# Multi-query attention with layer norms, followed by a top-2 expert feed-forward

A Trainium2 kernel in raw Bass, and a series of changes to it. Each change is traced through the code, then its result is given.

`attention_schedule` sorts all steps of the attention part into one list by slot and order, and every engine walks that list and issues its own share of each step. The tensor engine writes scores, transposes and projections into PSUM banks; the scalar engine does exponentials and copies, the vector engine maxima, reciprocals and normalisation, and GPSIMD the weight splits and most row sums. Operands of the larger products are split into a high and a low fp32r part, so that three matmuls approximate an fp32 product. Small rings such as `qh`, `prob`, `psums`, `raw`, `ao`, `rowmax` and `mrow` are reused, and counting semaphores, raised by the producing instruction and waited for by the next engine, order each reuse. A second block then runs the experts over the token groups.

## The inputs

The reference program's inputs, by name, type and shape:

~~~text
L0_attn_x: float32 [4, 512, 128]
L0_attn_ln1_g: float32 [128]
L0_attn_ln1_b: float32 [128]
L0_attn_Wq: float32 [128, 1024]
L0_attn_Wkv: float32 [128, 128]
L0_attn_Wo: float32 [1024, 128]
L0_attn_ln2_g: float32 [128]
L0_attn_ln2_b: float32 [128]
L0_ffn_gate_w: float32 [8, 128]
L0_ffn_gate_up_w: float32 [8, 1024, 128]
L0_ffn_down_w: float32 [8, 128, 512]
~~~

## The kernel

This version passes the check below. Parts that the changes do not touch are left out, as marked.

~~~python
from contextlib import ExitStack
import concourse.bass as bass
from concourse import mybir
F32 = mybir.dt.float32
F32R = mybir.dt.float32r
ALU = mybir.AluOpType
ACT = mybir.ActivationFunctionType
AX_X = mybir.AxisListType.X
P = 128
HEADS = 16
DH = 64
EPS = 1e-5
UH = 8
UP = UH // 2
JT = 4
TOP_K = 2
Q_SLOTS = 6
SUM_SLOTS = 6
RAW_SLOTS = 5
def attention_schedule(units):
    slots, lead = UH * JT, MAX_LEAD
    placed = []
    def place(slot, order, kind, u, a):
        placed.append((slot, order, (kind, u, a)))
    for n, kind in enumerate(IN_STEPS):
        place(FIRST_V_AT if kind in ("V", "VC") else -1000 + n, 4, kind, 0, 0)
        for b in range(1, units // 2):
            place(2 * slots * (b - 1) + IN_AT[n] + (LATER if b == 1 else 0), 4, kind, b, 0)
    for n, kind in enumerate(AFTER_STEPS):
        for b in range(units // 2 - 1):
            at = AFTER_AT if b < units // 2 - 2 else LATE_AFTER_AT
            place(2 * slots * (b + 1) + at[n], 4, kind, b, 0)
    for pair in range(units * UP):
        u, p = divmod(pair, UP)
        at = (-30, -13, *FIRST_Q_AT)[pair] if pair < 4 else 8 * pair - 19 - lead
        place(at, 3, "Q", u, p)
        place(at + 1, 3, "QHI", u, p)
        place(at + 1, 4, "QLO", u, p)
        for jt in range(JT):
            place(8 * pair + PV_AT[jt], 2, "PV", u, p * JT + jt)
        place(8 * pair + PV_AT[-1] + 1, 1, "RAW", u, p)
    for n in range(units * UP * JT):
        u, a = divmod(n, UP * JT)
        place(2 * n, 0, "EXP", u, a)
        place(FIRST_MAX_AT[n] if n < len(FIRST_MAX_AT) else 2 * n - 16 - lead, 1, "MAX", u, a)
    for n, (head, _) in enumerate(shifts(units)):
        place(FIRST_SHIFT_AT[n] if n < 2 else JT * head - lead + 1, 3, "SHIFT", n, 0)
    for u in range(units):
        after = slots * (u + 1)
        if u < units - 1:
            place(after + SUM_AT[0], 2.3, "SUM", u, 0)
            place(after + SUM_AT[1], 2.3, "SUM", u, 1)
            place(after + RECIP_AT[4], 5, "RSPLIT", u, 0)
            for c in range(UP):
                place(after + RECIP_AT[c], 5, "RECIP", u, c)
                place(after + NORM_AT[c], 5, "NORM", u, c)
                place(after + OUT_AT[c], 2.6, "OUT", u, c)
        else:
            for half, start in enumerate((after + HALF_AT[0], after + HALF_AT[1])):
                place(start, 6, "SUM", u, half)
                for c in range(4):
                    place(start + 1 + c, 6, "RECIP", u, 4 * half + c)
                place(start + 5, 6, "RSPLIT", u, half)
                for c in range(2):
                    pair = 2 * half + c
                    place(start + 6 + c, 8, "NORM", u, pair)
                    place(max(start + 8 + c, after + HALF_AT[1]), 9, "OUT", u, pair)
    for b in range(units // 2 - 1):
        place(slots * units + XSPLIT_AT[b], 9, "XSPLIT", b, 0)
    place(slots * units - 16, 9, "WSPLIT", 0, 0)
    return [step for _, _, step in sorted(placed, key=lambda entry: entry[:2])]
MAX_LEAD = 6
IN_STEPS = ("STAT0", "APPLY0", "XT", "XL", "K", "KL", "V", "VC")
IN_AT = (5, 14, 18, 18, 21, 22, 25, 26)
AFTER_AT = (29, 30, 33, 43, 51, 52, 54, 54, 55, 57, 58, 60, 62)
LATE_AFTER_AT = (29, 30, 33, 41, 44, 46, 47, 48, 49, 50, 52, 54, 56)
EXPERT_AFTER_AT = (0, 0, 2, 5, 7, 9, 10, 10, 10, 12, 12, 14, 16)
PV_AT = (3, 5, 7, 9)
FIRST_MAX_AT = (-15, -13, -11, -9, -7, -5, 0, 1, 2, 3, 4, 5, 6, 7, 8, 9)
NORM_AT = (15, 17, 20, 23)
OUT_AT = (19, 21, 25, 27)
RECIP_AT = (8, 9, 10, 12, 13)
SUM_AT = (-7, 7)
HALF_AT = (-9, 0)
XSPLIT_AT = (-15, -9, -9)
FIRST_Q_AT = (-3, 3)
FIRST_SHIFT_AT = (-6, 2)
FIRST_V_AT = 1
LATER = 8
VECTOR_HEADS = (3, 5, 7)
def shifts(units):
    return [(0, 2), (2, 2)] + [(head, 4) for head in range(4, units * UH, 4)]
def expert_groups(experts, batches):
    last = batches - 1
    first = [(0, g) for g in range(last)] + [(1, g) for g in range(last - 1)]
    first += [(0, last), (1, last - 1), (1, last)]
    return first + [(e, g) for e in range(2, experts) for g in range(batches)]
AFTER_STEPS = ("YT", "YSTAT", "YADD", "XSTAT", "XNORM", "X3T", "LOGIT", "CHOOSE0", "CHOOSE1", "CHOOSE2",
               "CHOOSE3", "CHOOSE4", "ROWS")
def kernel_body(nc, x, ln1_g, ln1_b, wq, wkv, wo, ln2_g, ln2_b, gate_wT, gate_upT, downT,
                              eye, head_rows, sum_rows, low_parts, lower, out):
    NB, S, D = x.shape
    T = NB * S
    TPB = S // P
    E = gate_wT.shape[1]
    F = gate_upT.shape[2] // 2
    FC = F // P
    UNITS = NB * HEADS // UH
    PAIRS = HEADS // 2
    SCALE = float(DH) ** -0.5
    assert D == P and S == 4 * P and JT == TPB and UNITS == 2 * NB
    x_t = x.rearrange("b (t p) d -> b p t d", p=P)
    out_t = out.rearrange("b (t p) d -> b p t d", p=P)
    combine_rows = nc.dram_tensor("combine_rows", [E, T], F32).ap()
    LB = NB - 1
    steps = attention_schedule(UNITS)
    shift_heads = shifts(UNITS)
    first_heads = [head for head, _ in shift_heads]
    shift_of = [n for n, (_, heads) in enumerate(shift_heads) for _ in range(heads // 2)]
    groups = expert_groups(E, NB)
    last_unit = UNITS - 1
    with ExitStack() as whole:
        def sb(stack, name, shape, dt=F32):
            return stack.enter_context(nc.sbuf_tensor(name, shape, dt))
        def ps(stack, name, shape):
            return stack.enter_context(nc.psum_tensor(name, shape, F32))
        def sem(name):
            return whole.enter_context(nc.semaphore(name))
        ident = sb(whole, "ident", [P, P])
        minus_half = sb(whole, "minus_half", [P, TPB])
        stats = sb(whole, "stats", [P, TPB, 6])
        moments = sb(whole, "moments", [P, TPB, 2])
        var_eps = sb(whole, "var_eps", [P, TPB])
        rstd = sb(whole, "rstd", [P, TPB])
        neg_mean = sb(whole, "neg_mean", [P, TPB])
        offset = sb(whole, "offset", [P, TPB])
        x1 = sb(whole, "x1", [P, NB * TPB, P])
        yT = sb(whole, "yT", [P, S])
        z = sb(whole, "z", [P, TPB, P])
        x3 = sb(whole, "x3", [P, TPB, P])
        x3T = sb(whole, "x3T", [P, T])
        g2 = sb(whole, "g2", [P, P])
        b2 = sb(whole, "b2", [P, P])
        gw = sb(whole, "gw", [P, E])
        tri = sb(whole, "tri", [P, E, E])
        most = sb(whole, "most", [P, TPB])
# ... lines 147 to 156 left out
        xl = sb(whole, "xl", [P, 2, S], F32R)
        wqh = sb(whole, "wqh", [P, HEADS * DH], F32R)
        wql = sb(whole, "wql", [P, HEADS * DH], F32R)
        qh = sb(whole, "qh", [P, Q_SLOTS, S], F32R)
        ql = sb(whole, "ql", [P, Q_SLOTS, S], F32R)
        x3_low = sb(whole, "x3_low", [P, T], F32R)
        wguh, wgul = [wqh], [wql]
        wdnh, wdnl = ([part[:, 0, :].rearrange("p (c n) -> p c n", n=P)] for part in (xh, xl))
        assert (UNITS * UP - 2) % Q_SLOTS == 0 and 2 * F == HEADS * DH and (NB - 1) % 2 == 1
        cb = qh[:, 2:6, :].bitcast(F32)
        x3h = ql[:, 2:6, :].rearrange("p g s -> p (g s)")
# ... lines 168 to 199 left out
        def link(dve, ins):
            ins.then_inc(dve_own, 1)
            count["dve"] += 1
            dve.wait_ge(dve_own, count["dve"])
        def link_pool(pool, ins):
            ins.then_inc(pool_own, 1)
            count["pool"] += 1
            pool.wait_ge(pool_own, count["pool"])
# ... lines 208 to 210 left out
        def ln_moments(dve, tile):
            if count["ln_dve"]:
                dve.wait_ge(ln_rstd, count["ln_dve"])
            count["ln_dve"] += 1
            for t in range(TPB):
                last = nc.vector.bn_stats(stats[:, t, :], tile[:, t, :])
            link(dve, last)
            for t in range(TPB):
                last = nc.vector.bn_aggr(moments[:, t, :], stats[:, t, :])
            last.then_inc(ln_stats, 1)
        def ln_rsqrt(pool, twice=False):
            scale, add = (1.0 + EPS, EPS * EPS) if twice else (1.0, EPS)
            count["ln_pool"] += 1
            pool.wait_ge(ln_stats, count["ln_pool"])
            if count["ln_pool"] >= 2:
                pool.wait_ge(*applied[count["ln_pool"] - 2])
            nc.gpsimd.tensor_scalar(neg_mean[:, :], moments[:, :, 0], -1.0, 1.0, ALU.mult, ALU.mult)
            link_pool(pool, nc.gpsimd.tensor_scalar(var_eps[:, :], moments[:, :, 1], scale, add, ALU.mult, ALU.add))
            link_pool(pool, nc.gpsimd.tensor_tensor(rstd[:, :], var_eps[:, :], minus_half[:, :], ALU.pow))
            nc.gpsimd.tensor_tensor(offset[:, :], neg_mean[:, :], rstd[:, :], ALU.mult).then_inc(ln_rstd, 1)
        def ln_apply(act, dst, src):
            count["ln"] += 1
            act.wait_ge(ln_rstd, count["ln"])
            for t in range(TPB):
                last = nc.scalar.activation(dst[:, t, :], src[:, t, :], ACT.Identity, bias=offset[:, t:t + 1],
                                            scale=rstd[:, t:t + 1])
            return last
        def after_bank_read(kind, b):
            return {"YT": (z_ready, b + 1), "X3T": (x3T_ready, b + 1), "LOGIT": (logit_less, b + 1),
                    "ROWS": (combT_ready, b + 1)}[kind]
        def after_tensor(pe, kind, b, bank):
            if kind == "YT":
                pe.wait_ge(y_ready, b + 1)
                for t in range(TPB):
                    last = nc.tensor.transpose(bank[:, t * P:(t + 1) * P], yT[:, t * P:(t + 1) * P], ident[:, :])
                last.then_inc(y_turned, 1)
            if kind == "X3T":
                pe.wait_ge(x3_ready, b + 1)
                for t in range(TPB):
                    last = nc.tensor.transpose(bank[:, t * P:(t + 1) * P], x3[:, t, :], ident[:, :])
                last.then_inc(x3_turned, 1)
            if kind == "LOGIT":
# ... lines 253 to 339 left out
        def load_expert(sp, e):
            sp.dma_start(wgu_raw[:, e % 2, :], gate_upT[e]).then_inc(gu_in[e % 2], 16)
            sp.dma_start(wdn_raw[:, e % 2, :, :],
                         downT[e].rearrange("(c p) n -> p c n", p=P)).then_inc(dn_in[e % 2], 16)
        def load_combine(sp, k):
            e, g = groups[k]
            sp.dma_start(cb[:, k % 4, :],
                         combine_rows[e, g * S:(g + 1) * S].partition_broadcast(P)).then_inc(cb_in[k % 4], 16)
        def x_high(act, g):
            nc.scalar.activation(x3h[:, g * S:(g + 1) * S], x3T[:, g * S:(g + 1) * S], ACT.Copy).then_inc(x3h_ready, 1)
        def x_low(dve, g):
            dve.wait_ge(x3h_ready, g + 1)
            nc.vector.tensor_tensor(x3l[:, g * S:(g + 1) * S], x3T[:, g * S:(g + 1) * S],
                                    x3h[:, g * S:(g + 1) * S].bitcast(F32), ALU.subtract).then_inc(x3l_ready, 1)
        def split_weights(pool, e):
            for raw_in, raw_ap, high, low in ((gu_in, wgu_raw[:, e % 2, :], wguh[e % 2][:, :], wgul[e % 2][:, :]),
                                              (dn_in, wdn_raw[:, e % 2, :, :], wdnh[e % 2][:, :, :],
                                               wdnl[e % 2][:, :, :])):
                pool.wait_ge(raw_in[e % 2], 16 * (e // 2 + 1))
                link_pool(pool, nc.gpsimd.tensor_scalar(high, raw_ap, 1.0, 1.0, ALU.mult, ALU.mult))
                nc.gpsimd.tensor_tensor(low, raw_ap, high.bitcast(F32), ALU.subtract).then_inc(w_split, 1)
        def after_sync(sp, kind, b):
            if kind == "ROWS":
                sp.wait_ge(combT_ready, b + 1)
                sp.dma_start(combine_rows[:, b * S:(b + 1) * S], combT[:, :]).then_inc(rows_out, 16)
        with ExitStack() as att:
# ... lines 366 to 406 left out
            (wkv_in, wq_in, wo_in, rows_set, wkv_split, wq_split, headsel_set,
             x_turned, xnT_sb, xh_ready, xl_ready, k_mm, kh_ready, kl_ready, v_mm, v_ready,
             q_mm, q_hi, q_lo, max_mm, max_done, shift_mm, mrow_ready, score_mm, exp_done,
             pv_mm, raw_ready, prob_folded, head_sum, sum_mm, recip_done, norm_mm, ao_ready,
             out_mm) = [sem(n) for n in names]
            def vector_sums(head):
                return head // UH == last_unit and head % UH in VECTOR_HEADS
            gpsimd_heads = [h for h in range(UNITS * UH) if not vector_sums(h)]
            vector_heads = [h for h in range(UNITS * UH) if vector_sums(h)]
            vec_sum = sem("vec_sum")
            def sums_done(eng, heads):
                eng.wait_ge(head_sum, sum(h < heads for h in gpsimd_heads))
                if any(h < heads for h in vector_heads):
                    eng.wait_ge(vec_sum, sum(h < heads for h in vector_heads))
            def recips(u, pair):
                return u + 1 + (u == last_unit and pair >= 2)
            def k_bank(b):
                return pv_ps if b == 0 else q_ps
            block = att.enter_context(nc.Block())
            @block.sync
            def _(sp):
                sp.dma_start(x1[:, 0:TPB, :], x_t[0]).then_inc(x1_in[0], 16)
                for dst, src in ((ident[:, :], eye), (gcol[:, :], ln1_g.rearrange("(p o) -> p o", o=1)),
                                 (bcol[:, :], ln1_b.rearrange("(p o) -> p o", o=1)),
                                 (hs_raw, head_rows), (sumsel[:, :, :], sum_rows), (low_rows[:, :], low_parts)):
                    sp.dma_start(dst, src).then_inc(consts_in, 16)
                sp.dma_start(wk_raw[:, 0:DH], wkv[:, 0:DH]).then_inc(wkv_in, 16)
                sp.dma_start(wk_raw[:, DH:P], wkv[:, 0:DH]).then_inc(wkv_in, 16)
                sp.dma_start(wv_raw, wkv[:, DH:2 * DH]).then_inc(wkv_in, 16)
                sp.dma_start(wq_raw, wq).then_inc(wq_in, 16)
                sp.dma_start(wof[:, :, :], wo.rearrange("(c p) n -> p c n", p=P)).then_inc(wo_in, 16)
# ... lines 438 to 442 left out
                for kind, u, a in steps:
                    if kind in AFTER_STEPS:
                        after_sync(sp, kind, u)
                    if kind == "V" and u == NB - 1:
                        for e in range(2):
                            load_expert(sp, e)
# ... lines 449 to 453 left out
            def _(pool):
                nc.gpsimd.memset(minus_half[:, :], -0.5).then_inc(half_set, 1)
                pool.wait_ge(half_set, 1)
                def split(raw_ap, high, low, done):
                    link_pool(pool, nc.gpsimd.tensor_scalar(high, raw_ap, 1.0, 1.0, ALU.mult, ALU.mult))
                    nc.gpsimd.tensor_tensor(low, raw_ap, high.bitcast(F32), ALU.subtract).then_inc(done, 1)
                for kind, u, a in steps:
                    if kind == "STAT0":
                        ln_rsqrt(pool, twice=True)
                    if kind == "STAT0" and u == 0:
                        pool.wait_ge(wkv_in, 48)
                        split(wk_raw, wkh[:, :], wkl[:, :], wkv_split)
                        split(wv_raw, wvh[:, :], wvl[:, :], wkv_split)
                        pool.wait_ge(wq_in, 16)
                        for c in range(2):
                            half = slice(c * S, (c + 1) * S)
                            split(wq_raw[:, half], wqh[:, half], wql[:, half], wq_split)
                    if kind == "Q" and u == 0 and a == 0:
                        pool.wait_ge(consts_in, 96)
                        nc.gpsimd.tensor_scalar(headsel[:, :, :], hs_raw, 1.0, 1.0, ALU.mult,
                                                ALU.mult).then_inc(headsel_set, 1)
                    if kind == "EXP" and a % JT == JT - 1:
                        pair = u * UP + a // JT
                        for head in (2 * pair, 2 * pair + 1):
                            if vector_sums(head):
                                continue
                            done = gpsimd_heads.index(head)
                            pool.wait_ge(exp_done, (pair + 1) * JT)
                            if done >= 1:
                                pool.wait_ge(head_sum, done)
                            nc.gpsimd.tensor_tensor(fold[:, :, :], prob[:, head % 4, 0:2, :],
                                                    prob[:, head % 4, 2:4, :], ALU.add).then_inc(prob_folded, 1)
                            pool.wait_ge(prob_folded, done + 1)
                            if head >= SUM_SLOTS:
                                pool.wait_ge(sum_mm, (head - SUM_SLOTS) // 4 + 1)
                            nc.gpsimd.tensor_tensor(psums[:, head % SUM_SLOTS, :], fold[:, 0, :], fold[:, 1, :],
                                                    ALU.add).then_inc(head_sum, 1)
                    if kind == "XL" and u >= 1:
                        pool.wait_ge(xh_ready, u + 1)
                        nc.gpsimd.tensor_tensor(xl[:, u % 2, :], xnT[:, :], xh[:, u % 2, :].bitcast(F32),
# ... lines 494 to 500 left out
            def _(dve):
                nc.vector.memset(rowmax[:, :, :, :], 0.0)
                dve.wait_ge(consts_in, 96)
                for row in range(2):
                    last = nc.vector.tensor_tensor(pick_row[:, row, :], ident[:, row:row + 1].broadcast_to([P, P]),
                                                   ident[:, DH + row:DH + row + 1].broadcast_to([P, P]), ALU.add)
                last.then_inc(rows_set, 1)
                for kind, u, a in steps:
                    b = u
                    if kind == "STAT0":
                        dve.wait_ge(x1_in[b], 16)
                        ln_moments(dve, x1[:, b * TPB:(b + 1) * TPB, :])
                    if kind == "XT":
                        dve.wait_ge(x_turned, b + 1)
                        if b == 0:
                            dve.wait_ge(consts_in, 96)
                        else:
                            dve.wait_ge(xh_ready, b)
                            dve.wait_ge(xl_ready, b)
                        nc.vector.tensor_scalar(xnT[:, :], q_ps[:, :], gcol[:, :], bcol[:, :], ALU.mult,
                                                ALU.add).then_inc(xnT_sb, 1)
                    if kind == "XL" and b == 0:
                        dve.wait_ge(xh_ready, 1)
                        nc.vector.tensor_tensor(xl[:, 0, :], xnT[:, :], xh[:, 0, :].bitcast(F32),
                                                ALU.subtract).then_inc(xl_ready, 1)
                    if kind == "KL":
                        dve.wait_ge(kh_ready, b + 1)
                        nc.vector.tensor_tensor(klo[:, b % 2, :], k_bank(b)[:, :], khh[:, b % 2, :].bitcast(F32),
                                                ALU.subtract).then_inc(kl_ready, 1)
                    if kind == "QLO":
                        k = u * UP + a
                        dve.wait_ge(q_hi, k + 1)
                        nc.vector.tensor_tensor(ql[:, k % Q_SLOTS, :], q_ps[:, :], qh[:, k % Q_SLOTS, :].bitcast(F32),
                                                ALU.subtract).then_inc(q_lo, 1)
                    if kind == "MAX":
                        k = u * UP * JT + a
                        pair, it = divmod(k, JT)
                        shift = shift_of[pair]
                        dve.wait_ge(max_mm, k + 1)
                        if k == 0:
                            dve.wait_ge(rows_set, 1)
                        if 2 * pair in first_heads and it == 0 and shift >= 2:
                            dve.wait_ge(shift_mm, shift - 1)
                        heads = rowmax[:, shift % 2, it, :].rearrange("p (h c) -> p h c", c=DH)
                        nc.vector.tensor_reduce(heads[:, :, pair % 2], max_ps[:, :, :], AX_X, ALU.max).then_inc(max_done, 1)
                    if kind == "EXP" and a % JT == JT - 1 and vector_sums(u * UH + 2 * (a // JT) + 1):
                        head = u * UH + 2 * (a // JT) + 1
                        dve.wait_ge(exp_done, (u * UP + a // JT + 1) * JT)
                        dve.wait_ge(sum_mm, (head - SUM_SLOTS) // 4 + 1)
                        nc.vector.tensor_reduce(psums[:, head % SUM_SLOTS, :],
                                                prob[:, head % 4, :, :].rearrange("p j s -> p s j"), AX_X,
                                                ALU.add).then_inc(vec_sum, 1)
                    if kind == "RECIP":
                        half, n = divmod(a, 4)
                        quarter = slice(n * P, (n + 1) * P)
                        if n == 0:
                            dve.wait_ge(sum_mm, 2 * u + half + 1 if u == last_unit else 2 * (u + 1))
                        last = nc.vector.reciprocal(rinv[:, quarter], sum_ps[:, quarter])
                        if n == 3:
                            link(dve, last)
                    if kind == "RSPLIT":
                        if u >= 1:
                            dve.wait_ge(norm_mm, u * UP + 2 * a)
                        link(dve, nc.vector.tensor_copy(rih[:, :], rinv[:, :]))
                        nc.vector.scalar_tensor_tensor(out=rhl[:, :], in0=rih[:, :].bitcast(F32),
                                                       scalar=low_rows[:, 0:1], in1=rinv[:, :], op0=ALU.mult,
                                                       op1=ALU.add).then_inc(recip_done, 1)
                    if kind == "NORM":
                        k = u * UP + a
                        dve.wait_ge(norm_mm, k + 1)
                        dve.wait_ge(raw_ready, k + 1)
                        if k >= 2:
# ... lines 573 to 577 left out
                    if kind in AFTER_STEPS:
                        after_vector(dve, kind, b, q_ps)
            @block.scalar
            def _(act):
                for kind, u, a in steps:
# ... lines 583 to 595 left out
                    if kind == "VC":
                        act.wait_ge(v_mm, b + 1)
                        nc.scalar.activation(v[:, b % 2, :, :], q_ps[:, 0:TPB * DH].rearrange("p (t d) -> p t d", d=DH),
                                             ACT.Copy).then_inc(v_ready, 1)
                    if kind == "SHIFT":
                        act.wait_ge(shift_mm, u + 1)
                        if u >= 2:
                            head, heads = shift_heads[u - 2]
                            act.wait_ge(score_mm, (head + heads) // 2 * JT)
                        nc.scalar.activation(mrow[:, u % 2, :], q_ps[:, :], ACT.Copy,
                                             scale=-1.0).then_inc(mrow_ready, 1)
                    if kind == "QHI":
                        k = u * UP + a
                        act.wait_ge(q_mm, k + 1)
                        if k >= Q_SLOTS:
                            act.wait_ge(score_mm, (k + 1 - Q_SLOTS) * JT)
                        nc.scalar.activation(qh[:, k % Q_SLOTS, :], q_ps[:, :], ACT.Copy).then_inc(q_hi, 1)
                    if kind == "EXP":
                        k = u * UP * JT + a
                        pair, jt = divmod(k, JT)
                        act.wait_ge(score_mm, k + 1)
                        if k == 0:
                            act.wait_ge(wkv_split, 2)
                            act.wait_ge(wq_split, 2)
                            act.wait_ge(headsel_set, 1)
                        elif pair >= 2 and jt == 0:
                            act.wait_ge(pv_mm, pair - 1)
                            for head in (2 * pair - 4, 2 * pair - 3):
                                if vector_sums(head):
                                    act.wait_ge(vec_sum, vector_heads.index(head) + 1)
                                else:
                                    act.wait_ge(prob_folded, gpsimd_heads.index(head) + 1)
                        two = slice(2 * (pair % 2), 2 * (pair % 2) + 2)
                        nc.scalar.activation(prob[:, two, jt, :], s_ps[:, :, :], ACT.Exp,
                                             scale=SCALE).then_inc(exp_done, 1)
                    if kind == "RAW":
                        k = u * UP + a
                        act.wait_ge(pv_mm, k + 1)
                        if k >= RAW_SLOTS:
                            act.wait_ge(ao_ready, k - RAW_SLOTS + 1)
                        nc.scalar.activation(raw[:, k % RAW_SLOTS, :], pv_ps[:, :], ACT.Copy).then_inc(raw_ready, 1)
                    if kind == "OUT" and (u * UP + a) % PAIRS == PAIRS - 1:
                        b = (u * UP + a) // PAIRS
                        act.wait_ge(out_mm, PAIRS * (b + 1))
# ... lines 640 to 646 left out
                    if kind in AFTER_STEPS:
                        after_scalar(act, kind, b, q_ps)
            @block.tensor
            def _(pe):
                def product(dst, wh, wl, mh, ml, start, stop):
                    nc.tensor.matmul(dst, wh, mh, start=start, stop=False, skip_group_check=True)
                    nc.tensor.matmul(dst, wl, mh, start=False, stop=False, skip_group_check=True)
                    return nc.tensor.matmul(dst, wh, ml, start=False, stop=stop, skip_group_check=True)
                def bank_read(kind, u, a):
                    if kind in AFTER_STEPS:
                        return after_bank_read(kind, u)
                    return {"XT": (xnT_sb, u + 1), "K": (kl_ready, u + 1), "V": (v_ready, u + 1),
                            "Q": (q_lo, u * UP + a + 1), "SHIFT": (mrow_ready, u + 1)}[kind]
                pe.wait_ge(consts_in, 96)
                in_bank = None
                for kind, u, a in steps:
                    b = u // 2
                    if kind in ("XT", "K", "V", "Q", "SHIFT", "YT", "X3T", "LOGIT", "ROWS") and (kind, u) != ("K", 0):
                        if in_bank:
                            pe.wait_ge(*bank_read(*in_bank))
                        in_bank = (kind, u, a)
                    if kind == "XT":
                        pe.wait_ge(xn_ready, u + 1)
                        for t in range(TPB):
                            last = nc.tensor.transpose(q_ps[:, t * P:(t + 1) * P], xn[:, t, :], ident[:, :])
                        last.then_inc(x_turned, 1)
                    if kind == "K":
# ... lines 674 to 678 left out
                    if kind == "V":
                        for t in range(TPB):
                            tile = slice(t * P, (t + 1) * P)
                            last = product(q_ps[:, t * DH:(t + 1) * DH], xh[:, u % 2, tile], xl[:, u % 2, tile],
                                           wvh[:, :], wvl[:, :], t == 0, t == TPB - 1)
                        last.then_inc(v_mm, 1)
                    if kind == "Q":
                        c = (u * UP + a) % PAIRS
                        if u == 0 and a == 0:
                            pe.wait_ge(wq_split, 2)
                            pe.wait_ge(xl_ready, 1)
                        wcols = slice(c * P, (c + 1) * P)
                        product(q_ps[:, :], wqh[:, wcols], wql[:, wcols], xh[:, b % 2, :], xl[:, b % 2, :],
                                True, True).then_inc(q_mm, 1)
                    if kind == "MAX":
                        k = u * UP * JT + a
                        pair, it = divmod(k, JT)
                        if it == 0:
                            pe.wait_ge(q_hi, pair + 1)
                        if k >= 1:
                            pe.wait_ge(max_done, k)
                        for hd in range(2):
                            rows = slice(DH * hd, DH * hd + DH)
                            last = nc.tensor.matmul(max_ps[:, hd, :], qh[rows, pair % Q_SLOTS, it * P:(it + 1) * P],
                                                    khh[rows, b % 2, :], start=True, stop=True)
                        last.then_inc(max_mm, 1)
                    if kind == "SHIFT":
                        head, heads = shift_heads[u]
                        pe.wait_ge(max_done, (head + heads) // 2 * JT)
                        for t in range(TPB):
                            last = nc.tensor.transpose(q_ps[:, t * P:(t + 1) * P], rowmax[:, u % 2, t, :],
                                                       ident[:, :])
                        last.then_inc(shift_mm, 1)
                    if kind == "EXP":
                        k = u * UP * JT + a
                        pair, jt = divmod(k, JT)
                        if a == 0 and u % 2 == 0:
                            pe.wait_ge(kl_ready, b + 1)
                        if jt == 0:
                            pe.wait_ge(q_lo, pair + 1)
                        if jt == 0 and 2 * pair in first_heads:
                            pe.wait_ge(mrow_ready, first_heads.index(2 * pair) + 1)
                        if k >= 1:
                            pe.wait_ge(exp_done, k)
                        keys = slice(jt * P, (jt + 1) * P)
                        slot = pair % Q_SLOTS
                        shift = shift_of[pair]
                        halves = [slice(DH * hd, DH * hd + DH) for hd in range(2)]
                        for hd, rows in enumerate(halves):
                            nc.tensor.matmul(s_ps[:, hd, :], khh[rows, b % 2, keys], qh[rows, slot, :],
                                             start=True, stop=False, skip_group_check=True)
                        for hd, rows in enumerate(halves):
                            nc.tensor.matmul(s_ps[:, hd, :], khh[rows, b % 2, keys], ql[rows, slot, :],
                                             start=False, stop=False, skip_group_check=True)
                        for hd, rows in enumerate(halves):
                            nc.tensor.matmul(s_ps[:, hd, :], klo[rows, b % 2, keys], qh[rows, slot, :],
                                             start=False, stop=False, skip_group_check=True)
                        for hd, rows in enumerate(halves):
                            last = nc.tensor.matmul(s_ps[:, hd, :], pick_row[rows, pair % 2, :],
                                                    mrow[rows, shift % 2, :], start=False, stop=True,
                                                    skip_group_check=True)
                        last.then_inc(score_mm, 1)
                    if kind == "PV":
                        pair, jt = divmod(a, JT)
                        k = u * UP + pair
                        pe.wait_ge(exp_done, k * JT + jt + 1)
                        if a == 0:
                            pe.wait_ge(v_ready, b + 1)
                        if jt == 0 and k >= 1:
                            pe.wait_ge(raw_ready, k)
                        for hd in range(2):
                            head = 2 * k + hd
                            last = nc.tensor.matmul(pv_ps[DH * hd:DH * hd + DH, :], v[:, b % 2, jt, :],
                                                    prob[:, head % 4, jt, :], start=(jt == 0),
                                                    stop=(jt == JT - 1))
                        if jt == JT - 1:
                            last.then_inc(pv_mm, 1)
                    if kind == "SUM":
                        k = 2 * u + a
                        sums_done(pe, 4 * (k + 1))
                        if a == 0 and u >= 1:
                            pe.wait_ge(ao_ready, u * UP)
                        if a == 1 and u == last_unit:
                            pe.wait_ge(ao_ready, u * UP + 2)
                        for i in range(4):
                            last = nc.tensor.matmul(sum_ps[32 * i:32 * i + 32, :],
                                                    sumsel[:, 2 if u == last_unit else a, :],
                                                    psums[:, (4 * k + i) % SUM_SLOTS, :],
# ... lines 767 to 769 left out
                    if kind == "NORM":
                        k = u * UP + a
                        pe.wait_ge(recip_done, recips(u, a))
                        if k >= 1:
                            pe.wait_ge(ao_ready, k)
                        nc.tensor.matmul(sum_ps[:, :], headsel[:, a, :], rhl[:, :], start=True,
                                         stop=True).then_inc(norm_mm, 1)
                    if kind == "OUT":
                        k = u * UP + a
                        c = k % PAIRS
                        pe.wait_ge(ao_ready, k + 1)
                        if k == 0:
                            pe.wait_ge(wo_in, 16)
                        if c == 0 and b >= 1:
                            pe.wait_ge(y_ready, b)
                        nc.tensor.matmul(y_ps[:, :], wof[:, c, :], ao[:, k % 2, :], start=c == 0,
                                         stop=c == PAIRS - 1).then_inc(out_mm, 1)
                    if kind in AFTER_STEPS:
                        after_tensor(pe, kind, u, q_ps)
        with ExitStack() as moe:
            for kept, name, shape in ((wguh, "wguh1", [P, 2 * F]), (wgul, "wgul1", [P, 2 * F]),
# ... lines 791 to 809 left out
            GROUPS = NB
            KS = E * GROUPS
            NS = KS * FC
            LAST_AFTER_AT = dict(zip(AFTER_STEPS, EXPERT_AFTER_AT))
            SPLIT_LAST_AT = 11
            SPLIT_WEIGHTS_AT = {6: 1, 26: 2}
            SPLIT_WEIGHTS_AT.update({((e - 1) * GROUPS + 1) * FC + 2: e for e in range(3, E)})
            DOWN_LAG = 3
            def scale_at(k):
                return k * FC - (2 if k == groups.index((0, LB)) else 6 if k >= 2 else 4)
            def after_steps(n):
                return [kind for kind in AFTER_STEPS if LAST_AFTER_AT[kind] == n]
            def down_done(eng, n):
                eng.wait_ge(down_mm, n + 1)
            block2 = moe.enter_context(nc.Block())
            @block2.sync
            def _(sp):
                def weights(e):
                    sp.wait_ge(w_split, 2 * (e - 1))
                    load_expert(sp, e)
                def combine(k):
                    sp.wait_ge(xe_ready, k - 3)
                    load_combine(sp, k)
# ... lines 833 to 838 left out
                for k in range(first_of_last, KS):
                    combine(k)
                    if k % GROUPS == 0 and 3 <= k // GROUPS + 1 < E:
                        weights(k // GROUPS + 1)
                for b in range(NB):
# ... lines 844 to 848 left out
                def split_scaled(k):
                    pool.wait_ge(xe_ready, k + 1)
                    if k >= 2:
                        pool.wait_ge(up_mm, (k - 1) * FC)
                    nc.gpsimd.tensor_scalar(xeh[:, k % 2, :], xe[:, k % 2, :], 1.0, 1.0, ALU.mult,
                                            ALU.mult).then_inc(xeh_ready, 1)
                    pool.wait_ge(xeh_ready, k + 1)
                    nc.gpsimd.tensor_tensor(xel[:, k % 2, :], xe[:, k % 2, :], xeh[:, k % 2, :].bitcast(F32),
                                            ALU.subtract).then_inc(xel_ready, 1)
# ... lines 858 to 871 left out
                def scale_x(k):
                    e, g = groups[k]
                    dve.wait_ge(cb_in[k % 4], 16 * (k // 4 + 1))
                    if g == LB:
                        dve.wait_ge(x3T_ready, NB)
                    if k >= 2:
                        dve.wait_ge(xel_ready, k - 1)
                    nc.vector.tensor_tensor(xe[:, k % 2, :], x3T[:, g * S:(g + 1) * S], cb[:, k % 4, :],
                                            ALU.mult).then_inc(xe_ready, 1)
                def accumulate(k):
                    e, g = groups[k]
                    cols = slice(g * S, (g + 1) * S)
                    dve.wait_ge(down_mm, (k + 1) * FC)
                    if e == 0:
                        nc.vector.tensor_copy(acc[:, cols], down_ps[:, k % 2, :]).then_inc(acc_done, 1)
                    else:
                        dve.wait_ge(acc_done, groups.index((e - 1, g)) + 1)
                        nc.vector.tensor_tensor(acc[:, cols], acc[:, cols], down_ps[:, k % 2, :],
                                                ALU.add).then_inc(acc_done, 1)
                def low_part(n):
                    dve.wait_ge(hh_ready, n + 1)
                    nc.vector.tensor_tensor(hl[:, n % 4, :], ha[:, n % 3, :], hh[:, n % 4, :].bitcast(F32),
                                            ALU.subtract).then_inc(hl_ready, 1)
                def add_result(b):
                    tiles = x1[:, b * TPB:(b + 1) * TPB, :]
                    dve.wait_ge(acc_turned, b + 1)
                    nc.vector.tensor_tensor(tiles, tiles, turn_ps[b % 2][:, :].rearrange("p (t d) -> p t d", d=P),
                                            ALU.add).then_inc(out_ready, 1)
# ... lines 900 to 927 left out
                def high_part(n):
                    act.wait_ge(ha_ready, n + 1)
                    if n >= 4:
                        down_done(act, n - 4)
                    nc.scalar.activation(hh[:, n % 4, :], ha[:, n % 3, :], ACT.Copy).then_inc(hh_ready, 1)
# ... lines 933 to 947 left out
                def product(dst, wh, wl, mh, ml, start, stop):
                    nc.tensor.matmul(dst, wh, mh, start=start, stop=False)
                    nc.tensor.matmul(dst, wl, mh, start=False, stop=False)
                    return nc.tensor.matmul(dst, wh, ml, start=False, stop=stop)
                def down(n):
                    k, fc = divmod(n, FC)
                    e = groups[k][0]
                    pe.wait_ge(hl_ready, n + 1)
                    if fc == 0 and k >= 2:
                        pe.wait_ge(acc_done, k - 1)
                    product(down_ps[:, k % 2, :], wdnh[e % 2][:, fc, :], wdnl[e % 2][:, fc, :],
                            hh[:, n % 4, :], hl[:, n % 4, :], fc == 0, fc == FC - 1).then_inc(down_mm, 1)
# ... lines 960 to 1022 left out
def kernel(**inputs):
# ... lines 1024 to 1027 left out
    def plain(name):
        return _np.ascontiguousarray(inputs[name])
    def turned(name, *axes):
        return _np.ascontiguousarray(_np.transpose(_np.asarray(inputs[name]), axes))
# ... lines 1032 to 1040 left out
    for name, a in data.items():
        arrays[f"in_{name}"] = a
        args.append(nc.dram_tensor(f"in_{name}", a.shape, _mybir.dt.from_np(a.dtype), kind="ExternalInput").ap())
    out = nc.dram_tensor("out_0", data["x"].shape, F32, kind="ExternalOutput").ap()
# ... lines 1045 to 1048 left out
~~~

## The check

Each version is built for the chip and then run in the instruction-level simulator with its race detector on. The run must end, and the outputs must be finite and agree with the reference within bounds. A version can fail by a data race (a PSUM bank conflict among them), a semaphore race, a deadlock, NaN or inf, wrong values, a read of memory that it has not written, or a refusal by the build. The simulator fills memory that was never written with NaN and refuses most reads of bytes that still belong to an earlier tile.

## Change 1, to the kernel above

~~~diff
--- before.py
+++ after.py
@@ -38,7 +38,7 @@
         place(at + 1, 4, "QLO", u, p)
         for jt in range(JT):
             place(8 * pair + PV_AT[jt], 2, "PV", u, p * JT + jt)
-        place(8 * pair + PV_AT[-1] + 1, 1, "RAW", u, p)
+        place(8 * pair + PV_AT[-1], 2.1, "RAW", u, p)
     for n in range(units * UP * JT):
         u, a = divmod(n, UP * JT)
         place(2 * n, 0, "EXP", u, a)
~~~

The change places each RAW step directly behind its pair's last PV step, in the same slot, instead of early in the next slot. Two things are to be checked: whether the `pv_mm` and `ao_ready` counts that RAW waits for come from steps that need nothing the scalar engine issues later, and whether the QHI, SHIFT and EXP steps now behind RAW can be delayed without a wait cycle.

RAW of pair k now has slot 8k + 9, order 2.1, and the PV with `jt == JT - 1` has the same slot, order 2. That PV needs `exp_done` 4k + 4, complete with the EXP at slot 8k + 6, and the pair's first PV needs `raw_ready` k from RAW k - 1. From k = 5 RAW also waits for `ao_ready` k - 4, the count of NORM k - 5. With k - 5 = 4u + c this NORM sits at 32(u + 1) + 15, 17, 20 or 23, and RAW k at 32(u + 1) + 17 + 8c. The closest case is 15 against 17, so both counts come from steps listed earlier.

The scalar queue is strict FIFO, as the Trainium skill's page "PSUM — Partial Sum Buffer" states, so a waiting RAW holds what follows. QHI, at 8 * pair - 24 or -29, -12, -2, 4, and SHIFT, at -6, 2 or 4 * head - 5, never lie between RAW's two positions. The EXP that falls behind RAW is index 4k + 5, slot 8k + 10, and PV k does not need it. Higher orders of slot 8k + 9 are listed after PV k and NORM k - 5 too. No circle forms.

Verdict: it passes the check.

Result: the version passed the check.

## Change 2, to the kernel above

~~~diff
--- before.py
+++ after.py
@@ -54,7 +54,7 @@
             for c in range(UP):
                 place(after + RECIP_AT[c], 5, "RECIP", u, c)
                 place(after + NORM_AT[c], 5, "NORM", u, c)
-                place(after + OUT_AT[c], 2.6, "OUT", u, c)
+                place(after + NORM_AT[c] + OUT_LAG, 5, "OUT", u, c)
         else:
             for half, start in enumerate((after + HALF_AT[0], after + HALF_AT[1])):
                 place(start, 6, "SUM", u, half)
@@ -77,8 +77,8 @@
 EXPERT_AFTER_AT = (0, 0, 2, 5, 7, 9, 10, 10, 10, 12, 12, 14, 16)
 PV_AT = (3, 5, 7, 9)
 FIRST_MAX_AT = (-15, -13, -11, -9, -7, -5, 0, 1, 2, 3, 4, 5, 6, 7, 8, 9)
-NORM_AT = (15, 17, 20, 23)
-OUT_AT = (19, 21, 25, 27)
+NORM_AT = (15, 18, 20, 23)
+OUT_LAG = 5
 RECIP_AT = (8, 9, 10, 12, 13)
 SUM_AT = (-7, 7)
 HALF_AT = (-9, 0)
~~~

The change places OUT five slots after its NORM with order 5, for every unit but the last, and moves the second NORM one slot later. Two things are to be checked: whether each OUT precedes the NORM that reuses its `ao[:, k % 2, :]` slot where both share a slot and order, and whether a batch's last OUT still precedes the YT step that needs `y_ready`.

Relative to `after`, NORM now sits at 15, 18, 20, 23 and OUT at 20, 23, 25, 28, all with order 5. NORM 2 shares slot 20 with OUT 0, and NORM 3 shares 23 with OUT 1; each pair shares an `ao` slot too. `sorted(placed, key=lambda entry: entry[:2])` keeps the placing order on ties, and the loop over `c` places OUT 0 and OUT 1 in earlier turns than NORM 2 and NORM 3. OUT 2 and OUT 3, at 25 and 28, precede the next unit's first NORMs at 47 and 50, or at 29 and 30 if that unit is the last. Each moved OUT precedes the NORM that reuses its slot, and stands five slots behind the NORM whose `ao_ready` it needs.

Batch b ends with pair 3 of unit 2b + 1, where `after` is 64(b + 1), so its last OUT is at 64(b + 1) + 28. YT is placed at `2 * slots * (b + 1) + at[n]`, and both `AFTER_AT` and `LATE_AFTER_AT` start with 29. The scalar engine's OUT part, which waits for `out_mm` 8(b + 1), thus stands one slot before YT's `y_ready` wait.

Verdict: it passes the check.

Result: the version passed the check.

## Change 3, on top of change 2

~~~diff
--- before.py
+++ after.py
@@ -48,8 +48,8 @@
     for u in range(units):
         after = slots * (u + 1)
         if u < units - 1:
-            place(after + SUM_AT[0], 2.3, "SUM", u, 0)
-            place(after + SUM_AT[1], 2.3, "SUM", u, 1)
+            place(after + SUM_AT[0], 5, "SUM", u, 0)
+            place(after + SUM_AT[1], 5, "SUM", u, 1)
             place(after + RECIP_AT[4], 5, "RSPLIT", u, 0)
             for c in range(UP):
                 place(after + RECIP_AT[c], 5, "RECIP", u, c)
@@ -85,7 +85,7 @@
 XSPLIT_AT = (-15, -9, -9)
 FIRST_Q_AT = (-3, 3)
 FIRST_SHIFT_AT = (-6, 2)
-FIRST_V_AT = 1
+FIRST_V_AT = 5
 LATER = 8
 VECTOR_HEADS = (3, 5, 7)
 def shifts(units):
@@ -116,7 +116,6 @@
     steps = attention_schedule(UNITS)
     shift_heads = shifts(UNITS)
     first_heads = [head for head, _ in shift_heads]
-    shift_of = [n for n, (_, heads) in enumerate(shift_heads) for _ in range(heads // 2)]
     groups = expert_groups(E, NB)
     last_unit = UNITS - 1
     with ExitStack() as whole:
@@ -535,14 +534,14 @@
                     if kind == "MAX":
                         k = u * UP * JT + a
                         pair, it = divmod(k, JT)
-                        shift = shift_of[pair]
+                        group, row = divmod(pair, 2)
                         dve.wait_ge(max_mm, k + 1)
                         if k == 0:
                             dve.wait_ge(rows_set, 1)
-                        if 2 * pair in first_heads and it == 0 and shift >= 2:
-                            dve.wait_ge(shift_mm, shift - 1)
-                        heads = rowmax[:, shift % 2, it, :].rearrange("p (h c) -> p h c", c=DH)
-                        nc.vector.tensor_reduce(heads[:, :, pair % 2], max_ps[:, :, :], AX_X, ALU.max).then_inc(max_done, 1)
+                        if row == 0 and it == 0 and group >= 2:
+                            dve.wait_ge(shift_mm, group)
+                        heads = rowmax[:, group % 2, it, :].rearrange("p (h c) -> p h c", c=DH)
+                        nc.vector.tensor_reduce(heads[:, :, row], max_ps[:, :, :], AX_X, ALU.max).then_inc(max_done, 1)
                     if kind == "EXP" and a % JT == JT - 1 and vector_sums(u * UH + 2 * (a // JT) + 1):
                         head = u * UH + 2 * (a // JT) + 1
                         dve.wait_ge(exp_done, (u * UP + a // JT + 1) * JT)
@@ -706,7 +705,7 @@
                         head, heads = shift_heads[u]
                         pe.wait_ge(max_done, (head + heads) // 2 * JT)
                         for t in range(TPB):
-                            last = nc.tensor.transpose(q_ps[:, t * P:(t + 1) * P], rowmax[:, u % 2, t, :],
+                            last = nc.tensor.transpose(q_ps[:, t * P:(t + 1) * P], rowmax[:, head // 4 % 2, t, :],
                                                        ident[:, :])
                         last.then_inc(shift_mm, 1)
                     if kind == "EXP":
@@ -722,7 +721,7 @@
                             pe.wait_ge(exp_done, k)
                         keys = slice(jt * P, (jt + 1) * P)
                         slot = pair % Q_SLOTS
-                        shift = shift_of[pair]
+                        shift = [n for n, (head, _) in enumerate(shift_heads) if head <= 2 * pair][-1]
                         halves = [slice(DH * hd, DH * hd + DH) for hd in range(2)]
                         for hd, rows in enumerate(halves):
                             nc.tensor.matmul(s_ps[:, hd, :], khh[rows, b % 2, keys], qh[rows, slot, :],
~~~

The change gives SUM order 5, moves the first V and VC to slot 5, and indexes `rowmax` by groups of two pairs in MAX and SHIFT. Two things are to be checked: whether the first PV's `v_ready` wait can be met by a V step issued earlier on the tensor engine, and whether pair 1's MAX writes to `rowmax` are ordered against the first SHIFT's reads.

The first PV, pair 0 and `jt` 0, has slot 3 from `PV_AT`, and there the tensor engine runs `pe.wait_ge(v_ready, b + 1)`. V 0 and VC 0 now take `FIRST_V_AT` = 5. `v_ready` rises in the scalar engine's VC, which waits for `v_mm`, which the tensor engine's V raises. The tensor engine would stand at slot 3 before its own V at slot 5: a deadlock, beginning at slot 3.

Pair 1 gives `group, row = divmod(pair, 2)` = 0, 1, so its MAX writes columns 1 and 65 of `rowmax[:, 0, it, :]`. The first SHIFT, head 0, transposes all 128 columns of `rowmax[:, 0, t, :]` after `max_done` 4, which covers MAX 0 to 3. MAX 4 is at slot -7 and SHIFT 0 at slot -6, so the vector engine's reduction needs only `max_mm` 5, raised before the transposes, and `group >= 2` skips the `shift_mm` wait. The write at `it` 0 and the read at `t` 0 are unordered: a data race, met before slot 3. `pick_row` takes only rows 0 and 64 for pair 0, so this overlap alone would not harm a chip's scores.

Verdict: it fails with a data race.

Result: the version failed with a data race.

~~~text
RaceCondition: Single-core race (core 0)
WRITE(rowmax) without proper synchronization with prior op READ(rowmax) which is PE instruction #24, but this WRITE is only synchronized with PE instructions through #23.
Prior Instruction I-2122 :  PE Matmult wait:S[max_done]>=4 out=[dt.float32@q_ps_set:[[512, 128], [1, 128]]] in=[dt.float32@ident_set:[[128, 128], [1, 128]], dt.float32@rowmax_set:[[1024, 128], [1, 128]]] start_tensor_calc=True stop_tensor_calc=True is_transpose=True tile_size=(128, 128) tile_position=(0, 0) 
Current Instruction I-616 : DVE TensorReduce wait:S[max_mm]>=5 out=[dt.float32@rowmax_set+1:[[1024, 128], [64, 2]]] in=[dt.float32@max_ps_set:[[1024, 128], [512, 2], [1, 512]]] op=AluOpType.max axis=AxisListType.X  update:S[max_done]++1
~~~

## Change 4, on top of change 2

~~~diff
--- before.py
+++ after.py
@@ -48,8 +48,8 @@
     for u in range(units):
         after = slots * (u + 1)
         if u < units - 1:
-            place(after + SUM_AT[0], 2.3, "SUM", u, 0)
-            place(after + SUM_AT[1], 2.3, "SUM", u, 1)
+            place(after + SUM_AT[0], 5, "SUM", u, 0)
+            place(after + SUM_AT[1], 5, "SUM", u, 1)
             place(after + RECIP_AT[4], 5, "RSPLIT", u, 0)
             for c in range(UP):
                 place(after + RECIP_AT[c], 5, "RECIP", u, c)
~~~

The change raises the order of both SUM steps from 2.3 to 5 for every unit but the last, leaving their slots unchanged. Two things are to be checked: whether the Q, V and OUT steps that now precede SUM in a shared slot wait on nothing that needs its `sum_mm`, and whether `sum_mm` still rises before any engine needs it to reuse `psums` or to start RECIP.

SUM (u, 0) sits at slot 32u + 25 and SUM (u, 1) at 32u + 39. In the first slot a V of order 4 and OUT (u - 1, 2) of order 5, placed a unit earlier, now come first; in the second, a Q of order 3. V and Q wait for `bank_read` of the last bank user, none of whose semaphores is `sum_mm`. OUT (u - 1, 2) waits for `ao_ready` 4u - 1, counted by NORMs up to slot 32u + 20, whose RECIP needs only `sum_mm` 2u from the unit before. Nothing ahead of SUM waits for it.

`sum_mm` is waited for in three places. For SUM number k = 2u + a, at slot 16k + 25 or 16k + 23, GPSIMD's first dependent head is 4k + 6, since `(head - SUM_SLOTS) // 4 + 1` is then k + 1; that head is pair 2k + 3, whose last EXP is at 16k + 30. The vector heads of the last unit use the same formula at their EXP. RECIP waits for 2(u + 1) at `after` + 8, and SUM (u, 1) is at `after` + 7. Every need lies behind its SUM.

Verdict: it passes the check.

Result: the version passed the check.

## Change 5, on top of change 4

~~~diff
--- before.py
+++ after.py
@@ -706,7 +706,7 @@
                         head, heads = shift_heads[u]
                         pe.wait_ge(max_done, (head + heads) // 2 * JT)
                         for t in range(TPB):
-                            last = nc.tensor.transpose(q_ps[:, t * P:(t + 1) * P], rowmax[:, u % 2, t, :],
+                            last = nc.tensor.transpose(q_ps[:, t * P:(t + 1) * P], rowmax[:, head // 4 % 2, t, :],
                                                        ident[:, :])
                         last.then_inc(shift_mm, 1)
                     if kind == "EXP":
~~~

The change makes the SHIFT step transpose `rowmax[:, head // 4 % 2, t, :]` instead of `rowmax[:, u % 2, t, :]`. Two things are to be checked: whether that index names, for every entry of `shift_heads`, the slot MAX filled through `shift_of[pair] % 2`, and whether the `max_done` wait in SHIFT and the `shift_mm` wait in MAX keep the transposed slot free of concurrent writes.

MAX fills `rowmax[:, shift % 2, it, :]` with `shift` from `shift_of`, so entry n of `shift_heads` uses slot n % 2: 0, 1, 0, 1. The new index `head // 4 % 2` for heads 0, 2, 4, 8 gives 0, 0, 1, 0. Only the first entry agrees; from entry 1 on SHIFT transposes the other slot, so SHIFT 1 takes slot 0, with pair 0's maxima, while pair 1's lie in slot 1.

SHIFT 1 waits for `max_done` (2 + 2) // 2 * 4 = 8, that is MAX 0 to 7. MAX 8 belongs to pair 2, `shift` 2, and writes slot 0 again; its wait is `dve.wait_ge(shift_mm, shift - 1)`, count 1, which covers SHIFT 0 alone. Both steps have slot 2, MAX with order 1 and SHIFT with order 3, so `max_mm` 9 is raised before the transposes and does not cover them. The vector engine may write `rowmax[:, 0, 0, :]` while the tensor engine transposes it: a data race. Pair 1's wrong maxima are a second fault, but they are first used by its EXP at slot 8, after the race at slot 2.

Verdict: it fails with a data race.

Result: the version failed with a data race.

~~~text
RaceCondition: Single-core race (core 0)
WRITE(rowmax) without proper synchronization with prior op READ(rowmax) which is PE instruction #67, but this WRITE is only synchronized with PE instructions through #66.
Prior Instruction I-2179 :  PE Matmult wait:S[max_done]>=8 out=[dt.float32@q_ps_set:[[512, 128], [1, 128]]] in=[dt.float32@ident_set:[[128, 128], [1, 128]], dt.float32@rowmax_set:[[1024, 128], [1, 128]]] start_tensor_calc=True stop_tensor_calc=True is_transpose=True tile_size=(128, 128) tile_position=(0, 0) 
Current Instruction I-627 : DVE TensorReduce wait:S[shift_mm]>=1 out=[dt.float32@rowmax_set:[[1024, 128], [64, 2]]] in=[dt.float32@max_ps_set:[[1024, 128], [512, 2], [1, 512]]] op=AluOpType.max axis=AxisListType.X  update:S[max_done]++1
~~~
